# A change to a kernel

A Trainium2 kernel in Tile for eight cores. Each change is traced through the code before it is run; then its result is given, and at the end why.

## The inputs

From the reference program:

~~~python
kernel_name = 'mk_recurrent_d1_jaxref_r4_9406a7'
_drawn_inputs = setup_float32
def setup_float32(seed: int=0):
    np.random.seed(seed)
    _w = jnp.asarray
    def _L0_attn_setup():
        import jax, jax.numpy as jnp
        import numpy as np
        import math
        EMBED_DIM = 256
        NUM_HEADS = 16
        HEAD_DIM = EMBED_DIM // NUM_HEADS
        key = jax.random.key(0)
        ks = jax.random.split(key, 5)
        B, S, D = (2, 512, EMBED_DIM)
        s = 1.0 / math.sqrt(D)
        x = jax.random.normal(ks[0], (B, S, D), dtype=jnp.float32)
        W_qkv = jax.random.normal(ks[1], (3 * D, D), dtype=jnp.float32) * s
        b_qkv = jax.random.normal(ks[2], (3 * D,), dtype=jnp.float32) * 0.01
        W_out = jax.random.normal(ks[3], (D, D), dtype=jnp.float32) * s
        b_out = jax.random.normal(ks[4], (D,), dtype=jnp.float32) * 0.01
        return {'x': x, 'W_qkv': W_qkv, 'b_qkv': b_qkv, 'W_out': W_out, 'b_out': b_out}
    _L0_attn_in = _L0_attn_setup()
    def _L0_ffn_setup():
        import jax, jax.numpy as jnp
        import numpy as np
        B, S, H = (2, 1024, 256)
        I = 128
        E = 8
        TOPK = 2
        NGROUP = 2
        TOPK_GROUP = 1
        ROUTED_SCALE = 1.0
        def _silu(x):
            return x * jax.nn.sigmoid(x)
        key = jax.random.key(0)
        ks = jax.random.split(key, 9)
        def w(k, shape, s=0.05):
            return jax.random.normal(k, shape, dtype=jnp.float32) * s
        return {'hidden_states': jax.random.normal(ks[0], (B, S, H), dtype=jnp.float32), 'router_weight': w(ks[1], (E, H)), 'correction_bias': w(ks[2], (E,)), 'w_gate': w(ks[3], (E, H, I)), 'w_up': w(ks[4], (E, H, I)), 'w_down': w(ks[5], (E, I, H)), 'sw_gate': w(ks[6], (H, I)), 'sw_up': w(ks[7], (H, I)), 'sw_down': w(ks[8], (I, H))}
    _L0_ffn_in = _L0_ffn_setup()
    _d = {'L0_attn_x': _L0_attn_in['x'], 'L0_attn_W_qkv': _L0_attn_in['W_qkv'], 'L0_attn_b_qkv': _L0_attn_in['b_qkv'], 'L0_attn_W_out': _L0_attn_in['W_out'], 'L0_attn_b_out': _L0_attn_in['b_out'], 'L0_ffn_router_weight': _L0_ffn_in['router_weight'], 'L0_ffn_correction_bias': _L0_ffn_in['correction_bias'], 'L0_ffn_w_gate': _L0_ffn_in['w_gate'], 'L0_ffn_w_up': _L0_ffn_in['w_up'], 'L0_ffn_w_down': _L0_ffn_in['w_down'], 'L0_ffn_sw_gate': _L0_ffn_in['sw_gate'], 'L0_ffn_sw_up': _L0_ffn_in['sw_up'], 'L0_ffn_sw_down': _L0_ffn_in['sw_down']}
    _x0 = _d['L0_attn_x']
    _d['L0_attn_x'] = jax.random.normal(jax.random.fold_in(jax.random.key(0), 1), (4, 2048, 256), dtype=_x0.dtype)
    del _x0
    return _d
def setup_float32(seed=0):
    import zlib
    import numpy as np
    out = dict(_drawn_inputs(seed))
    spreads = {}
    factors = {'L0_attn_b_qkv': 35.608,
     'L0_attn_b_out': 44.359,
     'L0_ffn_correction_bias': 14.972,
     'L0_ffn_router_weight': 3.602}
    for name, (base, spread) in spreads.items():
        noise = np.random.default_rng([zlib.crc32(name.encode()), seed]).standard_normal(out[name].shape)
        drawn = base * np.exp(spread * noise) if base else spread * noise
        out[name] = jnp.asarray(drawn.astype(out[name].dtype))
    for name, factor in factors.items():
        out[name] = (out[name] * factor).astype(out[name].dtype)
    return out
def setup_inputs():
    return {k: jnp.asarray(v).astype(jnp.bfloat16) for k, v in setup_float32(0).items()}
~~~

## The kernel

This version passes the check below.

~~~python
import math
import ml_dtypes
import numpy as np
import concourse.bass as bass
import concourse.tile as tile
from concourse import mybir
F32 = mybir.dt.float32
BF = mybir.dt.bfloat16
ALU = mybir.AluOpType
AF = mybir.ActivationFunctionType
ENG = mybir.EngineType
NH = 16
CSHIFT = 24.0
WIN = [80, 112, 160, 272, 288, 352, 480, 720, 1000, 1408, 2048, 2048, 2048, 2048, 2048, 2048]
def input_shard_spec():
    return {"L0_attn_x": (("core_a", "core_b"), None, None)}
def _consts():
    bf = ml_dtypes.bfloat16
    pos = np.zeros((2, 4, 2048), np.float32)
    l = np.arange(2048)
    for half in range(2):
        vp = l if half == 0 else (l // 128) * 128 + 127 - (l % 128)
        pos[half, 0] = 1.0
        pos[half, 1] = vp & ~7
        pos[half, 2] = vp & 7
        pos[half, 3] = 1.0
    aug = np.zeros((3, 2, 4, 4, 32), np.float32)
    slopes = 2.0 ** (-np.arange(NH) / 2.0)
    for h in range(NH):
        g, hh = divmod(h, 4)
        s = np.float32(4.0 * slopes[h])
        sh = np.float32(bf(s))
        sm = np.float32(bf(s - sh))
        q, k = aug[:, 0, g, hh], aug[:, 1, g, hh]
        q[1, 16] = q[2, 17] = q[1, 18] = q[2, 19] = -1.0
        q[0, 20] = q[0, 21] = sh
        q[0, 22] = q[0, 23] = sm
        q[0, 24] = 1.0
        k[0, 16] = k[0, 17] = sh
        k[0, 18] = k[0, 19] = sm
        k[1, 20] = k[2, 21] = k[1, 22] = k[2, 23] = 1.0
        k[0, 24] = -4.0 * CSHIFT
    p = np.arange(128)
    dmat = np.abs(p[:, None] - p[None, :]).astype(np.float64)
    em = np.exp(-slopes[None, :, None] * dmat[:, None, :])
    ident = np.eye(128)
    sel = np.zeros((128, 128))
    for hh in range(4):
        sel[32 * hh + 16, 32 * hh : 32 * hh + 32] = 1.0
    vec = np.zeros((128, 2), np.float32)
    r = p % 32
    vec[:, 0] = np.where((r >= 16) & (r < 24), -1.0, 1.0)
    vec[:, 1] = np.where((r >= 16) & (r < 24), 0.0, 1.0)
    misc = np.concatenate([ident, sel], 1)
    return (pos.astype(bf), aug.reshape(3, 1024).astype(bf), em.reshape(128, 2048).astype(bf),
            misc.astype(bf), vec)
CHUNKS = [(0, 512), (512, 768), (768, 1024)]
GROUPS = [3, 2, 1, 0]
SUPERS = [[[3], [2], [1], [0]], [[3, 0], [2, 1]], [[3, 0], [2, 1]]]
NC = len(CHUNKS)
def _segments(h, c):
    w = WIN[h]
    q0, q1 = CHUNKS[c]
    out = []
    for kt in range(16):
        lo, hi = max(q0, 128 * kt - w), min(q1, 128 * kt + 128 + w)
        if lo >= hi:
            continue
        d0, d1 = 128 * kt, 128 * kt + 128
        for a, b, v in ((lo, min(hi, d0), 1), (max(lo, d0), min(hi, d1), 2), (max(lo, d1), hi, 0)):
            if a < b:
                out.append((kt, a, b, v))
    return out
def _banks(h, c):
    segs = _segments(h, c)
    diag, rest = [s for s in segs if s[3] == 2], [s for s in segs if s[3] != 2]
    banks, cur, fill, nd = [], [], 0, 0
    for kt, a, b, v in diag + rest:
        while a < b:
            n = min(b - a, 512 - fill)
            cur.append((fill, kt, a, a + n, v))
            fill += n
            nd += n if v == 2 else 0
            a += n
            if fill == 512:
                banks.append((h, cur, fill, nd, max(s[1] for s in cur)))
                cur, fill, nd = [], 0, 0
    if cur:
        banks.append((h, cur, fill, nd, max(s[1] for s in cur)))
    return sorted(banks, key=lambda b: (b[4] // 4 if c == 0 else 0, b[2] < 512, b[3] > 0))
def _items(gs, c):
    heads = [4 * g + hh for g in gs for hh in range(4)]
    per = {h: _banks(h, c) for h in heads}
    n = sum(len(p) for p in per.values())
    idx = dict.fromkeys(heads, 0)
    order, last = [], []
    while len(order) < n:
        best = min((h for h in heads if idx[h] < len(per[h])),
                   key=lambda h: (h % 4 in last[-2:], per[h][idx[h]][4] // 4 if c == 0 else 0, (idx[h] + 0.5) / len(per[h])))
        order.append(per[best][idx[best]])
        idx[best] += 1
        last.append(best % 4)
    return [sorted(order[i : i + 3], key=lambda b: -b[2]) for i in range(0, n, 3)]
class _Work:
    def __init__(self, keys, fn, ready=None, cost=0.5, urgent=False):
        self.keys, self.fn, self.ready, self.cost, self.urgent = keys, fn, ready or (lambda: True), cost, urgent
def kernel(tc, ins, outs):
    nc = tc.nc
    pos_np, aug_np, em_np, misc_np, vec_np = _consts()
    pos_d = nc.inline_tensor(pos_np, name="pos_rows")
    aug_d = nc.inline_tensor(aug_np, name="aug_rows")
    em_d = nc.inline_tensor(em_np, name="diag_decay")
    misc_d = nc.inline_tensor(misc_np, name="ident_sel")
    vec_d = nc.inline_tensor(vec_np, name="sign_vec")
    comb_d = nc.dram_tensor("comb_rows", [64, 128], BF)
    U32 = mybir.dt.uint32
    x_in = ins["L0_attn_x"]
    out = outs[0]
    v = nc.vector
    with tc.sbuf_pool(name="const", bufs=1) as cp, tc.sbuf_pool(name="work", bufs=1) as wp, \
            tc.psum_pool(name="ps", bufs=1) as pp, \
            tc.manual_schedule(engines={ENG.PE, ENG.Activation, ENG.DVE, ENG.SP, ENG.Pool}):
        T = lambda pool, shape, dt, name, **kw: pool.tile(shape, dt, name=name, **kw)
        W = lambda shape, dt, tag, bufs=2: wp.tile(shape, dt, name=tag, tag=tag, bufs=bufs)
        xs = [T(cp, [128, 4, 256], BF, f"x{i}") for i in range(4)]
        misc = T(cp, [128, 2, 128], BF, "misc")
        ident = misc[:, 0, :]
        sel4 = misc[:, 1, :].rearrange("p (h m) -> p h m", m=32)[:, :, 0]
        wn = W([128, 3, 512], BF, "P", 5)[:].rearrange("p a (b k) -> p (a b) k", b=2)
        posr = T(cp, [128, 2048], BF, "posr")
        augt = T(cp, [128, 2, 4, 128], BF, "augt")
        vec = T(cp, [128, 2], F32, "vec")
        bvb = T(cp, [128, 256], BF, "bvb")
        em = T(cp, [128, 16, 128], BF, "em")
        rw = T(cp, [8, 256], BF, "rw")
        cb = T(cp, [128, 8], BF, "cb")
        wo = T(cp, [128, 2, 256], BF, "wo")
        bob = T(cp, [128, 256], BF, "bob")
        wg = T(cp, [128, 9, 2, 128], BF, "wg")
        wu = T(cp, [128, 9, 2, 128], BF, "wu")
        wd = T(cp, [128, 9, 256], BF, "wd")
        wqk = T(cp, [128, 2, 2, 4, 4, 32], BF, "wqk")
        wv = T(cp, [128, 2, 256], BF, "wv")
        wop = T(cp, [128, 2, 4, 4, 32], BF, "wop")
        woT = T(cp, [128, 4, 256], BF, "woT")
        xnT = [T(cp, [128, 2, 512], BF, f"xnT{i}") for i in range(4)]
        xT = {}
        KT = [[T(cp, [128, 512], BF, f"KT{g}_{t}") for t in range(4)] for g in range(4)]
        QT = [[T(cp, [128, 3, 512], BF, f"QT{g}_{c}") for c in range(2)] for g in range(4)]
        V = [T(cp, [128, 4, 16, 18], BF, f"V{t}") for t in range(4)]
        gate = T(cp, [128, 8, 256], BF, "gate")
        xb = T(cp, [128, 8, 256], BF, "xb")
        hT = {}
        cbb = T(cp, [128, 8, 8, 128], BF, "cbb")
        stat = T(cp, [128, 16, 2], F32, "stat")
        mhalf = T(cp, [128, 4, 1], F32, "mhalf")
        On = [{} for _ in CHUNKS]
        rank = T(cp, [128, 8], F32, "rt_rank")
        ones = T(cp, [128, 128], BF, "ones")
        rwT = T(cp, [128, 2, 8], BF, "rwT")
        acc = pp.tile([128, 512], F32, name="acc")
        h_sp = nc.sync.partition_id() % 2
        h_act = nc.scalar.partition_id() % 2
        h_dve = v.partition_id() % 2
        def load_x(e, hv, lt):
            start = hv * (128 * (15 - lt)) + (1 - hv) * (128 * lt)
            e.dma_start(out=xs[lt // 4][:, lt % 4, :], in_=x_in[0, bass.ds(start, 128), :])
        nc.gpsimd.dma_start(out=misc[:], in_=misc_d[:, :].rearrange("p (a b) -> p a b", a=2))
        for lt in range(0, 3):
            load_x(nc.sync, h_sp, lt)
        nc.scalar.dma_start(out=wn[:, 0:4, :], in_=ins["L0_attn_W_qkv"][0:512, :].rearrange("(r p) k -> p r k", p=128))
        load_x(nc.scalar, h_act, 3)
        v.memset(wqk[:].bitcast(U32), 0)
        v.memset(posr[:, 0:512].bitcast(U32), 0)
        v.memset(acc[:], 0.0)
        nc.gpsimd.memset(augt[:].bitcast(U32), 0)
        nc.gpsimd.memset(mhalf[:], -0.5)
        nc.sync.dma_start(out=posr[0:4, 0:512], in_=pos_d[bass.ds(h_sp, 1), :, 0:512].rearrange("a r l -> (a r) l"))
        nc.gpsimd.dma_start(out=augt[0:3, :, :, :].rearrange("p a g m -> p (a g m)"), in_=aug_d[:, :])
        bq = ins["L0_attn_b_qkv"]
        for a in range(2):
            (nc.gpsimd if a else nc.sync).dma_start(
                out=augt[3:4, a, :, :].rearrange("p g (h m) -> p (g h) m", h=4)[:, :, 0:16],
                in_=bq[256 * a : 256 * a + 256].rearrange("(o gh d) -> o gh d", o=1, d=16))
        nc.scalar.dma_start(out=vec[:], in_=vec_d[:, :])
        nc.scalar.dma_start(out=em[:, 12:16, :], in_=em_d[:, 1536:2048].rearrange("p (h i) -> p h i", h=4))
        for lt in range(4, 8):
            load_x(nc.sync, h_sp, lt)
        nc.sync.dma_start(out=wn[:, 4:6, :], in_=ins["L0_attn_W_qkv"][512:768, :].rearrange("(r p) k -> p r k", p=128))
        nc.sync.dma_start(out=bvb[:], in_=bq[512:768].rearrange("(o d) -> o d", o=1).to_broadcast([128, 256]))
        nc.gpsimd.memset(posr[:, 512:2048].bitcast(U32), 0)
        for lt in range(8, 16):
            load_x(nc.sync, h_sp, lt)
        for t in range(4):
            nc.gpsimd.memset(V[t][:, :, :, 16:17], 1.0)
        nc.sync.dma_start(out=posr[0:4, 512:2048], in_=pos_d[bass.ds(h_sp, 1), :, 512:2048].rearrange("a r l -> (a r) l"))
        nc.sync.dma_start(out=em[:, 0:12, :], in_=em_d[:, 0:1536].rearrange("p (h i) -> p h i", h=12))
        nc.sync.dma_start(out=rw[:], in_=ins["L0_ffn_router_weight"][:, :])
        nc.sync.dma_start(out=cb[:], in_=ins["L0_ffn_correction_bias"][:].rearrange("(o e) -> o e", o=1).to_broadcast([128, 8]))
        for dst, big, small in ((wg, "w_gate", "sw_gate"), (wu, "w_up", "sw_up")):
            for k in range(2):
                nc.sync.dma_start(out=dst[:, 0:8, k, :], in_=ins["L0_ffn_" + big][:, 128 * k : 128 * k + 128, :].rearrange("e p i -> p e i"))
            nc.sync.dma_start(out=dst[:, 8, :, :], in_=ins["L0_ffn_" + small][:, :].rearrange("(k p) i -> p k i", p=128))
        nc.sync.dma_start(out=wd[:, 0:8, :], in_=ins["L0_ffn_w_down"][:, :, :].rearrange("e p h -> p e h"))
        nc.sync.dma_start(out=wd[:, 8, :], in_=ins["L0_ffn_sw_down"][:, :])
        nc.sync.dma_start(out=wo[:], in_=ins["L0_attn_W_out"][:, :].rearrange("(r p) k -> p r k", p=128))
        nc.sync.dma_start(out=bob[:], in_=ins["L0_attn_b_out"][:].rearrange("(o d) -> o d", o=1).to_broadcast([128, 256]))
        def ps_s(name="S"):
            return pp.tile([128, 3, 512], F32, name=name, tag="S", bufs=2)
        state = {"tail": False, "t": 0}
        def ps_m(name="m", dt=F32):
            if state["tail"]:
                return ps_s(name)[:, 0, :]
            return pp.tile([128, 512 if dt == F32 else 1024], dt, name=name, tag="m", bufs=1)[:]
        def keep_warm(n):
            m = ps_m("warm")
            for i in range(n):
                nc.tensor.matmul(m, wqk[:, 0, 0, 0, :, :].rearrange("p h m -> p (h m)"),
                                 wqk[:].rearrange("p a k g h m -> p (a k g h m)")[:, 0:512], start=True, stop=True)
        post = {}
        def later(n, fn):
            post.setdefault(state["t"] + n, []).append(fn)
        xns = {}
        sts = {}
        def ln_a(tb, js=range(4)):
            for j in js:
                if j == 0:
                    sts[tb] = W([128, 4, 6], F32, "st")
                v.bn_stats(sts[tb][:, j, :], xs[tb][:, j, :])
                v.bn_aggr(stat[:, 4 * tb + j, :], sts[tb][:, j, :])
            if 3 in js:
                blk = stat[:, 4 * tb : 4 * tb + 4, 1:2]
                v.tensor_scalar(blk, blk, 1e-5, None, ALU.add)
                nc.gpsimd.tensor_tensor(blk, blk, mhalf[:], ALU.pow)
        def ln_b(tb, js=range(4), eng=v):
            if 0 in js:
                xns[tb] = W([128, 4, 256], BF, "xn", 3)
            xn = xns[tb]
            for j in js:
                eng.tensor_scalar(xn[:, j, :], xs[tb][:, j, :], stat[:, 4 * tb + j, 0:1],
                                  stat[:, 4 * tb + j, 1:2], ALU.subtract, ALU.mult)
        def transpose_block(src, dst):
            pt = ps_m("pt", BF)
            pv = pt.rearrange("p (k j t) -> p k j t", k=2, j=4)
            for j in range(4):
                for k in range(2):
                    nc.tensor.transpose(pv[:, k, j, :], src[:, j, 128 * k : 128 * k + 128], ident)
            v.tensor_copy(dst if isinstance(dst, bass.AP) else dst[:], pv.rearrange("p k j t -> p k (j t)"))
        def transpose_raw(i):
            xT[i] = W([128, 4, 256], BF, "xn", 3)[:].rearrange("p a b -> p (a b)").rearrange("p (k n) -> p k n", k=2)
            transpose_block(xs[i], xT[i])
        def proj(a, g, tb, dst_ps):
            for k in range(2):
                nc.tensor.matmul(dst_ps, wqk[:, a, k, g, :, :].rearrange("p h m -> p (h m)"), xnT[tb][:, k, :],
                                 start=(k == 0), stop=False)
            nc.tensor.matmul(dst_ps, augt[:, a, g, :], posr[:, 512 * tb : 512 * tb + 512], start=False, stop=True)
        def proj_k(g, tb):
            ps = ps_m("pk")
            proj(1, g, tb, ps)
            v.tensor_copy(KT[g][tb][:], ps)
        def q_versions(q):
            v.tensor_scalar(q[:, 2, :], q[:, 0, :], vec[:, 1:2], None, ALU.mult)
            v.tensor_scalar(q[:, 1, :], q[:, 0, :], vec[:, 0:1], None, ALU.mult)
        def proj_q(g, c):
            ps = ps_m("pq")
            proj(0, g, c, ps)
            v.tensor_copy(QT[g][c][:, 0, :], ps)
            q_versions(QT[g][c])
        def proj_v(tb, jj, ps=None):
            ps = ps_m("pv") if ps is None else ps
            for j in (2 * jj, 2 * jj + 1):
                o = 256 * (j % 2)
                for k in range(2):
                    nc.tensor.matmul(ps[:, o : o + 256], xnT[tb][:, k, 128 * j : 128 * j + 128], wv[:, k, :],
                                     start=(k == 0), stop=(k == 1))
            v.tensor_tensor(
                V[tb][:, 2 * jj : 2 * jj + 2, :, 0:16], ps.rearrange("p (j h d) -> p j h d", j=2, h=16),
                bvb[:].rearrange("p (j h d) -> p j h d", j=1, h=16).to_broadcast([128, 2, 16, 16]), ALU.add)
        def prep_wo():
            pt = ps_m("pwo", BF)
            pv = pt.rearrange("p (g r n) -> p g r n", g=4, r=2)
            for g in range(4):
                for r in range(2):
                    nc.tensor.transpose(pv[:, g, r, :], wop[:, r, g, :, :].rearrange("p h m -> p (h m)"), ident)
            v.tensor_copy(woT[:], pv.rearrange("p g r n -> p g (r n)"))
        R = lambda n: T(cp, [128, 8, 8], F32, n)
        B8 = lambda ap: ap.to_broadcast([128, 8, 8])
        raw = T(cp, [128, 72], F32, "rt_raw")
        t0, sc, sf, mk, oh, oh2, wt = (R(f"rt{i}") for i in range(7))
        S1 = lambda n: T(cp, [128, 16, 1], F32, n)
        pA, pB, pC, pD, gsum = (S1(f"rg{i}") for i in range(5))
        gm = T(cp, [128, 8, 2], F32, "rt_gm")
        m1 = T(cp, [128, 8, 1], F32, "rt_m1")
        wtb = T(cp, [128, 64], BF, "rt_wtb")
        combT = T(cp, [64, 128], BF, "combT")
        rops = []
        class _Deferred:
            def __getattr__(self, name):
                return lambda *a, **k: rops.append(lambda: getattr(v, name)(*a, **k))
        dv = _Deferred()
        def router_a():
            pt = ps_m("prw", BF)
            for k in range(2):
                nc.tensor.transpose(pt[:, 8 * k : 8 * k + 8], rw[:, 128 * k : 128 * k + 128], ident[0:8, 0:8])
            v.tensor_copy(rwT[:].rearrange("p k e -> p (k e)"), pt[:, 0:16])
        def router_b():
            lg = ps_m("plg")
            for k in range(2):
                nc.tensor.matmul(lg[:, 64:72], ones[:], rwT[:, k, :], start=(k == 0), stop=(k == 1))
            for t in range(8):
                for k in range(2):
                    nc.tensor.matmul(lg[:, 8 * t : 8 * t + 8], xT[t // 4][:, k, 128 * (t % 4) : 128 * (t % 4) + 128],
                                     rwT[:, k, :], start=(k == 0), stop=(k == 1))
            v.tensor_copy(raw[:], lg[:, 0:72])
            mean8 = stat[:, 0:8, 0:1]
            rstd8 = stat[:, 0:8, 1:2]
            wsum = raw[:, 64:72].rearrange("p (o e) -> p o e", o=1).to_broadcast([128, 8, 8])
            v.tensor_tensor(t0[:], B8(mean8), wsum, ALU.mult)
            v.tensor_tensor(t0[:], raw[:, 0:64].rearrange("p (t e) -> p t e", t=8), t0[:], ALU.subtract)
            v.tensor_tensor(t0[:], t0[:], B8(rstd8), ALU.mult)
            later(1, lambda: nc.scalar.activation(sc[:], t0[:], AF.Tanh, scale=0.5))
            later(2, lambda: (router_c(), router_d(), router_e()))
        def router_c():
            dv.tensor_scalar(sc[:], sc[:], 0.5, 0.5, ALU.mult, ALU.add)
            cbf = cb[:].rearrange("p (o e) -> p o e", o=1).to_broadcast([128, 8, 8])
            dv.tensor_tensor(sf[:], sc[:], cbf, ALU.add)
            g4 = sf[:].rearrange("p t (g e) -> p (t g) e", g=2)
            e4 = [g4[:, :, i : i + 1] for i in range(4)]
            dv.tensor_tensor(pA[:], e4[0], e4[1], ALU.max)
            dv.tensor_tensor(pB[:], e4[0], e4[1], ALU.min)
            dv.tensor_tensor(pC[:], e4[2], e4[3], ALU.max)
            dv.tensor_tensor(pD[:], e4[2], e4[3], ALU.min)
            dv.tensor_tensor(gsum[:], pA[:], pC[:], ALU.max)
            dv.tensor_tensor(pA[:], pA[:], pC[:], ALU.min)
            dv.tensor_tensor(pB[:], pB[:], pD[:], ALU.max)
            dv.tensor_tensor(pA[:], pA[:], pB[:], ALU.max)
            dv.tensor_tensor(gsum[:], gsum[:], pA[:], ALU.add)
            gsv = gsum[:].rearrange("p (t g) o -> p t (g o)", g=2)
            dv.tensor_tensor(gm[:, :, 0:1], gsv[:, :, 0:1], gsv[:, :, 1:2], ALU.is_ge)
            dv.tensor_tensor(gm[:, :, 1:2], gsv[:, :, 0:1], gsv[:, :, 1:2], ALU.is_lt)
            dv.tensor_tensor(mk[:].rearrange("p t (g e) -> p t g e", g=2),
                            sf[:].rearrange("p t (g e) -> p t g e", g=2),
                            gm[:].rearrange("p t (g o) -> p t g o", o=1).to_broadcast([128, 8, 2, 4]), ALU.mult)
        def router_d():
            rk = rank[:].rearrange("p (o e) -> p o e", o=1).to_broadcast([128, 8, 8])
            def argmax(dst):
                dv.tensor_reduce(m1[:], mk[:], mybir.AxisListType.X, ALU.max)
                dv.tensor_tensor(dst[:], mk[:], B8(m1[:]), ALU.is_equal)
                dv.tensor_tensor(dst[:], dst[:], rk, ALU.mult)
                dv.tensor_reduce(m1[:], dst[:], mybir.AxisListType.X, ALU.max)
                dv.tensor_tensor(dst[:], B8(m1[:]), rk, ALU.is_equal)
            argmax(oh)
            dv.scalar_tensor_tensor(mk[:], oh[:], -1e30, mk[:], ALU.mult, ALU.add)
            argmax(oh2)
        def router_e():
            dv.tensor_tensor(oh[:], oh[:], oh2[:], ALU.add)
            dv.tensor_tensor(wt[:], oh[:], sc[:], ALU.mult)
            dv.tensor_reduce(m1[:], wt[:], mybir.AxisListType.X, ALU.add)
            dv.tensor_scalar(m1[:], m1[:], 1e-20, None, ALU.add)
            dv.reciprocal(m1[:], m1[:])
            dv.tensor_tensor(wt[:], wt[:], B8(m1[:]), ALU.mult)
            dv.tensor_scalar(wtb[:], wt[:].rearrange("p t e -> p (t e)"), 0.5, None, ALU.mult)
            rops.append(lambda: state.update(comb=True))
        def router_f():
            state["cbb"] = True
            pt2 = ps_m("prt", BF)
            nc.tensor.transpose(pt2[0:64, 0:128], wtb[:], ident)
            v.tensor_copy(combT[:], pt2[0:64, 0:128])
            nc.sync.dma_start(out=comb_d[:, :], in_=combT[:])
            nc.sync.dma_start(out=cbb[:].rearrange("p t e l -> p (t e l)"),
                              in_=comb_d[:, :].rearrange("(o a) l -> o (a l)", o=1).to_broadcast([128, 8192]))
            nc.gpsimd.tensor_scalar(wd[:, 8, :], wd[:, 8, :], 0.5, None, ALU.mult)
            nc.gpsimd.tensor_scalar(bob[:], bob[:], 0.5, None, ALU.mult)
            nc.gpsimd.tensor_scalar(
                wop[:, :, :, :, 0:16].rearrange("p r g h d -> p r (g h) d"),
                wo[:].rearrange("p r (gh d) -> p r gh d", d=16), 0.5, None, ALU.mult)
        def ffn_pair(q, es):
            cell = {}
            def unit(u, e):
                if q not in hT:
                    hT[q] = W([128, 9, 256], BF, "hT")
                if u == 0:
                    state["pairs"] = state.get("pairs", 0) + 1
                    cell["gu"] = W([128, 2, 2, 256], BF, "gu", 2)
                gu = cell["gu"]
                o = 256 * (q % 2)
                m = ps_m("fgu")
                for a, w in ((0, wg), (1, wu)):
                    for k in range(2):
                        nc.tensor.matmul(m[:, 256 * a : 256 * a + 256], w[:, e, k, :], xnT[q // 2][:, k, o : o + 256],
                                         start=(k == 0), stop=(k == 1))
                v.tensor_copy(gu[:, u, :, :], m.rearrange("p (a n) -> p a n", a=2))
                if u == len(es) - 1:
                    act()
            def act():
                n, e = len(es), es[0]
                gu = cell["gu"][:, 0:n, :, :]
                p = W([128, 2, 256], F32, "fp")[:, 0:n, :]
                nc.gpsimd.tensor_tensor(p, gu[:, :, 0, :], gu[:, :, 1, :], ALU.mult)
                if e < 8:
                    nc.gpsimd.tensor_tensor(
                        p.rearrange("p u (t l) -> p u t l", t=2), p.rearrange("p u (t l) -> p u t l", t=2),
                        cbb[:, 2 * q : 2 * q + 2, e : e + 2, :].rearrange("p t u l -> p u t l"), ALU.mult)
                th = W([128, 2, 256], F32, "ft")[:, 0:n, :]
                later(1, lambda: nc.scalar.activation(th, gu[:, :, 0, :], AF.Tanh, scale=0.5))
                def fin():
                    v.scalar_tensor_tensor(hT[q][:, e : e + n, :], th, 1.0, p, ALU.add, ALU.mult)
                    state[("h", q)] = state.get(("h", q), 0) + 1
                    state["pairs"] -= 1
                later(4, fin)
            return [(lambda u=u, e=e: unit(u, e),
                     (lambda: "gu" in cell) if u else (lambda: state.get("cbb") and state.get("pairs", 0) < 2)) for u, e in enumerate(es)]
        def ffn_down(q):
            cell = {}
            def part(j, s):
                if j == 0 and s == 0:
                    cell["y"] = W([128, 2, 256], BF, "ysb")
                if s == 0:
                    cell["m"] = ps_m("fd")
                m = cell["m"]
                for e in (range(5), range(5, 9))[s]:
                    nc.tensor.matmul(m[:, 0:256], hT[q][:, e, 128 * j : 128 * j + 128], wd[:, e, :],
                                     start=(e == 0), stop=(e == 8))
                state["held"] = s == 0
                if s == 0:
                    return
                y = cell["y"]
                v.tensor_copy(y[:, j, :], m[:, 0:256])
                if j == 1:
                    th = W([128, 2, 256], F32, "ft")
                    t = 2 * q
                    later(1, lambda: nc.scalar.activation(th[:], y[:], AF.Tanh, scale=0.5))
                    def fin():
                        v.scalar_tensor_tensor(gate[:, t : t + 2, :], th[:], 1.0, y[:], ALU.add, ALU.mult)
                        nc.gpsimd.tensor_tensor(xb[:, t : t + 2, :], gate[:, t : t + 2, :],
                                                bob[:].rearrange("p (o d) -> p o d", o=1).to_broadcast([128, 2, 256]), ALU.mult)
                        nc.gpsimd.tensor_tensor(xb[:, t : t + 2, :], xb[:, t : t + 2, :],
                                                xs[q // 2][:, t % 4 : t % 4 + 2, :], ALU.add)
                        later(5, lambda: state.update({("gate", q): True}))
                    later(3, fin)
            return [lambda j=j, s=s: part(j, s) for j in range(2) for s in range(2)]
        def emit_qk(item):
            S = ps_s()
            for b, (h, segs, fill, nd, top) in enumerate(item):
                g, hh = divmod(h, 4)
                r = slice(32 * hh, 32 * hh + 32)
                for (o, kt, a, z, ver) in segs:
                    c = a // 512
                    nc.tensor.matmul(S[:, b, o : o + z - a],
                                     KT[g][kt // 4][r, 128 * (kt % 4) : 128 * (kt % 4) + 128],
                                     QT[g][c][r, ver, a - 512 * c : z - 512 * c],
                                     start=True, stop=True, skip_group_check=True)
            return S
        def emit_exp(item, S):
            P = W([128, 3, 512], BF, "P", 5)
            b = 0
            while b < len(item):
                e = b + 1
                while e < len(item) and item[e][2] == item[b][2]:
                    e += 1
                f = item[b][2]
                nc.scalar.activation(P[:, b:e, 0:f], S[:, b:e, 0:f], AF.Exp, scale=0.25)
                b = e
            return P
        def emit_diag(item, P):
            for b, (h, segs, fill, nd, top) in enumerate(item):
                if nd:
                    pa = P[:, b, 0:nd].rearrange("p (k i) -> p k i", i=128)
                    v.tensor_tensor(pa, pa, em[:, h : h + 1, :].to_broadcast([128, nd // 128, 128]), ALU.mult)
        def emit_pv(st):
            for b, (h, segs, fill, nd, top) in enumerate(st["item"]):
                hh = h % 4
                for (o, kt, a, z, ver) in segs:
                    grp = st["grp"]
                    grp["left"][hh] -= 1
                    q0 = CHUNKS[st["c"]][0] - 256 * st["gs"].index(h // 4)
                    nc.tensor.matmul(acc[32 * hh : 32 * hh + 17, a - q0 : z - q0],
                                     V[kt // 4][:, kt % 4, h, 0:17], st["P"][:, b, o : o + z - a],
                                     start=not grp["started"][hh], stop=(grp["left"][hh] == 0), skip_group_check=True)
                    grp["started"][hh] = True
            if st["last"]:
                finish_group(st["gs"], st["c"])
        def finish_group(gs, c):
            o = W([128, 512], BF, "oa")
            v.tensor_copy(o[:], acc[:])
            cell = {}
            def den():
                m = ps_m("dn")
                for j in range(4):
                    nc.tensor.matmul(m[:, 4 * j : 4 * j + 4], o[:, 128 * j : 128 * j + 128], sel4, start=True, stop=True)
                rc = W([128, 16], F32, "rc")
                v.reciprocal(rc[:], m[:, 0:16])
                rb = cell["rb"] = W([128, 16, 32], BF, "rb")
                v.tensor_copy(rb[:], rc[:].rearrange("p (a o) -> p a o", o=1).to_broadcast([128, 16, 32]))
            def mul():
                m = ps_m("db")
                rb = cell["rb"][:].rearrange("p (j h) m -> p j (h m)", j=4)
                for j in range(4):
                    nc.tensor.matmul(m[:, 128 * j : 128 * j + 128], rb[:, j, :], ident, start=True, stop=True)
                on = On[c][SUPERS[c].index(gs)] = W([128, 512], BF, f"On{c}_{SUPERS[c].index(gs)}", 1)
                v.tensor_tensor(on[:], o[:], m, ALU.mult)
                if gs == SUPERS[c][-1]:
                    state[("on", c)] = True
            at = 1 if state.get("held") else 0
            fifo[at:at] = [_Work((), den, None, 0.15, True), _Work((), mul, None, 0.25, True)]
        obs = {}
        def out_tile(c, j):
            nt = (CHUNKS[c][1] - CHUNKS[c][0]) // 128
            if c not in obs:
                obs[c] = T(cp, [128, nt, 256], BF, f"ob{c}")
            t = CHUNKS[c][0] // 128 + j
            m = ps_m("op")
            for i, (g, sup, col) in enumerate((g, n, 256 * gs.index(g)) for n, gs in enumerate(SUPERS[c]) for g in gs):
                nc.tensor.matmul(m[:, 0:256], On[c][sup][:, col + 128 * j : col + 128 * j + 128], woT[:, g, :],
                                 start=(i == 0), stop=(i == 3))
            tmp = W([128, 256], BF, "et")
            v.tensor_tensor(tmp[:], m[:, 0:256], gate[:, t, :], ALU.mult)
            slot = h_dve * (nt - 1 - j) + (1 - h_dve) * j
            v.tensor_tensor(obs[c][:, bass.ds(slot, 1), :].rearrange("p o d -> p (o d)"), tmp[:], xb[:, t, :], ALU.add)
            if j == nt - 1:
                gather(c, obs[c])
        def gather(c, ob):
            q0, q1 = CHUNKS[c]
            nt = (q1 - q0) // 128
            every = {c: cp.tile([128, 8192], BF, name=f"every{c}", tag="every", bufs=1)}
            ev = every[c][:, 0 : 2048 * nt].rearrange("p (r f) -> p r f", r=8)
            with tc.collective(replica_groups=[list(range(8))], shared_outs=[ev], sems=1) as cc:
                (recv,) = cc.sems
                cc.remote_dma_broadcast_einops(ev, ob[:].rearrange("p j d -> p (j d)"), remote_sem=recv,
                                               repeat="R p f -> S p R f")
                cc.wait_inc(recv, 16, acquire=[ev])
            ev = ev.rearrange("p (b h) (j d) -> p h b j d", h=2, j=nt)
            for half in range(2):
                lo = q0 if half == 0 else 2048 - q1
                eng = nc.scalar if c == NC - 1 and half else nc.sync
                for b in range(4):
                    eng.dma_start(out=out[b, lo : lo + q1 - q0, :].rearrange("(j p) d -> p j d", p=128), in_=ev[:, half, b])
        steps = []
        for c in range(NC):
            for gs in SUPERS[c]:
                items = _items(gs, c)
                grp = {"left": [0] * 4, "started": [False] * 4}
                for it in items:
                    for (h, segs, fill, nd, top) in it:
                        grp["left"][h % 4] += len(segs)
                for n, it in enumerate(items):
                    steps.append({"item": it, "gs": gs, "c": c, "grp": grp, "last": n == len(items) - 1})
        def needs(st):
            ks = {("q", g, CHUNKS[st["c"]][0] // 512) for g in st["gs"]}
            for (h, segs, fill, nd, top) in st["item"]:
                for s in segs:
                    ks.add(("k", h // 4, s[1] // 4))
                    ks.add(("v", s[1] // 4))
            return ks
        dve_fifo, fifo = [], []
        add = lambda keys, fn, ready=None, cost=0.5: fifo.append(_Work(keys, fn, ready, cost))
        done = set()
        def run(w):
            w.fn()
            done.update(w.keys)
        def ln_ready(tb):
            return lambda: ("ln", tb) in done
        for jj in range(2):
            add([("v", 0)], lambda jj=jj: proj_v(0, jj), None, 0.55)
        for j in range(2, 4):
            dve_fifo.append(_Work([], lambda j=j: ln_a(2, [j])))
        for j in range(4):
            dve_fifo.append(_Work([("ln", 2)] if j == 3 else [], lambda j=j: ln_b(2, [j])))
        for j in range(4):
            dve_fifo.append(_Work([], lambda j=j: ln_a(3, [j])))
        dve_fifo.append(_Work([("ln", 3)], lambda: ln_b(3, eng=nc.gpsimd)))
        for tb in range(1, 4):
            add([], lambda tb=tb: transpose_block(xns[tb], xnT[tb]), ln_ready(tb), 0.45)
            add([("k", 3, tb)], lambda tb=tb: proj_k(3, tb), ln_ready(tb), 0.8)
            for jj in range(2):
                add([("v", tb)], lambda tb=tb, jj=jj: proj_v(tb, jj), ln_ready(tb), 0.55)
        for g in (2, 1, 0):
            add([("q", g, 0)], lambda g=g: proj_q(g, 0), None, 0.8)
            for tb in range(4):
                add([("k", g, tb)], lambda g=g, tb=tb: proj_k(g, tb), None, 0.8)
            if g == 2:
                for i in range(2):
                    add([], lambda i=i: transpose_raw(i), None, 0.45)
                add([], router_a, None, 0.1)
                add([], router_b, None, 0.5)
            if g == 0:
                add([], router_f, lambda: state.get("comb"), 0.1)
        add([], prep_wo, lambda: state.get("cbb"), 0.45)
        def ffn(q):
            for es in ((0, 1), (2, 3), (4, 5), (6, 7), (8,)):
                for f, rd in ffn_pair(q, es):
                    add([("ffn", q)], f, rd, 0.55)
            for f in ffn_down(q):
                add([("ffn", q)], f, lambda: state.get(("h", q)) == 5, 0.6)
        def outs_of(c):
            q0, q1 = CHUNKS[c]
            for j in range((q1 - q0) // 128):
                add([], lambda j=j: out_tile(c, j), lambda: state.get(("on", c)) and all(state.get(("gate", q)) for q in range(q0 // 256, q1 // 256)), 0.55)
        for g in GROUPS:
            add([("q", g, 1)], lambda g=g: proj_q(g, 1), None, 0.8)
        ffn(0)
        ffn(1)
        outs_of(0)
        ffn(2)
        outs_of(1)
        ffn(3)
        outs_of(2)
        total = sum(w.cost for w in fifo)
        spent = [0.0]
        def pop(q=fifo):
            for i, w in enumerate(q):
                if w.ready():
                    q.pop(i)
                    run(w)
                    if q is fifo and not w.urgent:
                        spent[0] += w.cost
                    return True
            return False
        def force(keys):
            while any(k in w.keys for w in fifo for k in keys):
                while not fifo[0].ready() and dve_fifo:
                    pop(dve_fifo)
                pop()
        ln_a(0)
        pw = [ps_s("pw0"), ps_s("pw1")]
        for a in range(2):
            for k in range(2):
                b16 = pw[a][:, k, :].bitcast(BF)
                for r in range(2):
                    nc.tensor.transpose(b16[:, 128 * r : 128 * r + 128], wn[:, 2 * a + r, 128 * k : 128 * k + 128], ident)
        for a in range(2):
            for k in range(2):
                nc.scalar.copy(wqk[:, a, k, :, :, 0:16],
                               pw[a][:, k, :].bitcast(BF)[:, 0:256].rearrange("p (g h d) -> p g h d", g=4, h=4))
        keep_warm(5)
        ln_a(1, [0, 1])
        ln_b(0)
        ptx = [pw[a][:, 2, :].bitcast(BF) for a in range(2)]
        for k in range(2):
            for j in range(4):
                nc.tensor.transpose(ptx[k][:, 128 * j : 128 * j + 128], xns[0][:, j, 128 * k : 128 * k + 128], ident)
        v.tensor_copy(xnT[0][:, 0, :], ptx[0][:, 0:512])
        nc.scalar.copy(xnT[0][:, 1, :], ptx[1][:, 0:512])
        ln_a(1, [2, 3])
        ln_a(2, [0, 1])
        keep_warm(1)
        pqk = [ps_s("pqk0"), ps_s("pqk1")]
        q = QT[3][0]
        proj(0, 3, 0, pqk[0][:, 0, :])
        nc.scalar.copy(q[:, 0, :], pqk[0][:, 0, :])
        proj(1, 3, 0, pqk[1][:, 0, :])
        nc.scalar.copy(KT[3][0][:], pqk[1][:, 0, :])
        q_versions(q)
        done.update([("q", 3, 0), ("k", 3, 0)])
        keep_warm(3)
        steps[0]["S"] = emit_qk(steps[0]["item"])
        ln_b(1)
        done.add(("ln", 1))
        b16 = ps_m("pwv", BF)
        for k in range(2):
            for r in range(2):
                nc.tensor.transpose(b16[:, 256 * k + 128 * r : 256 * k + 128 * r + 128], wn[:, 4 + r, 128 * k : 128 * k + 128], ident)
        v.tensor_copy(wv[:].rearrange("p k n -> p (k n)"), b16[:, 0:512])
        for e in range(8):
            nc.gpsimd.memset(rank[:, e : e + 1], float(8 - e))
        nc.gpsimd.memset(ones[:], 1.0)
        nc.gpsimd.memset(wop[:].bitcast(U32), 0)
        pend = []
        def flush_pv(limit):
            n = 0
            while pend and n < limit:
                st = pend.pop(0)
                emit_pv(st)
                n += 1
                if st["last"]:
                    break
        n = len(steps)
        def cost_of(st):
            act, per = 0.05, {}
            for b in st["item"]:
                act += 0.03 + b[2] / 1200
                per[b[0]] = per.get(b[0], 0) + sum(0.04 + (s[3] - s[2]) / 1950 for s in b[1])
            return max(0.03, act - 2 * max(per.values()) - 0.25)
        starts = [0.0]
        for st in steps:
            starts.append(starts[-1] + cost_of(st))
        due = {}
        for t, st in enumerate(steps):
            for k in needs(st):
                due.setdefault(k, t - 3 if k[0] != "v" else t - 1)
        for q, c in ((0, 0), (1, 0), (2, 1), (3, 2)):
            due[("ffn", q)] = max(t for t, st in enumerate(steps) if st["c"] == c) - (8 if c == 2 else 4)
        def rate(t):
            best, cum = 0.0, 0.0
            for w in fifo:
                cum += w.cost
                d = min([due.get(k, n - 2) for k in w.keys] + [n - 2])
                best = max(best, cum / max(0.5, starts[max(d, t)] - starts[t]))
            return best
        credit = 0.0
        for t in range(n):
            state["t"] = t
            st = steps[t]
            st["P"] = emit_exp(st["item"], st["S"])
            for fn in post.pop(t, []):
                fn()
            if t + 1 < n:
                force({k for k in needs(steps[t + 1]) if k[0] != "v"})
                steps[t + 1]["S"] = emit_qk(steps[t + 1]["item"])
            if t >= 2:
                pend.append(steps[t - 2])
            if fifo and fifo[0].urgent:
                pop()
            else:
                credit += cost_of(st) * rate(t)
                before = spent[0]
                if fifo and credit > 0:
                    pop()
                    credit -= spent[0] - before
                if spent[0] == before:
                    keep_warm(2)
                credit = min(credit, 1.0)
            if t >= 1:
                emit_diag(steps[t - 1]["item"], steps[t - 1]["P"])
            pop(dve_fifo)
            if t < 7:
                pop(dve_fifo)
            for fn in rops[:2]:
                fn()
            del rops[:2]
            if len(pend) >= 2:
                force({k for st in pend[:2] for k in needs(st)})
                flush_pv(2)
        emit_diag(steps[n - 1]["item"], steps[n - 1]["P"])
        pend.extend(steps[n - 2 :])
        while pend:
            flush_pv(9)
        state["tail"] = True
        t = n
        while fifo or post:
            state["t"] = t
            for fn in post.pop(t, []):
                fn()
            pop()
            t += 1
~~~

## The check

Each version is built for the chip and then run in the instruction-level simulator with its race detector on. The run must end, and the outputs must be finite and agree with the reference within bounds. A version can fail by a data race, a semaphore race, a deadlock, NaN or inf, wrong values, a read of memory that it has not written, or a refusal by the build. The simulator fills memory that was never written with NaN and refuses most reads of bytes that still belong to an earlier tile. Tile gives a tile its slot at its first write; tiles of one tag take their slots in the order in which the code first writes them, while other ready work may be reordered; a deadlock over slots is found when the kernel is built. The race detector takes semaphore waits and drains, with what follows from them, as order. Queue order serves between TensorE's matmuls and transposes, except in the row-tile case below; on another engine it does not order a compute instruction's write after an earlier compute instruction's read, whatever the distance. It also counts as data races, when nothing orders them, two engines on one PSUM bank and 32-partition quadrant, reads included; two matmuls from different row tiles of one tiling mode into one bank and quadrant; and two Pool instructions in which different Q7 cores both read or both write the same 16 partitions, the cores being counted from each operand's start partition. A wait on an engine's compute instruction covers its earlier compute instructions. Most reads of SBUF or PSUM bytes last written under another tensor's name are refused, padding included.

## Change 1, to the kernel above

~~~diff
--- before.py
+++ after.py
@@ -490,6 +490,7 @@
                     nc.tensor.matmul(m[:, 4 * j : 4 * j + 4], o[:, 128 * j : 128 * j + 128], sel4, start=True, stop=True)
                 rc = W([128, 16], F32, "rc")
                 v.reciprocal(rc[:], m[:, 0:16])
+                cell["t"] = state["t"] + 2
                 rb = cell["rb"] = W([128, 16, 32], BF, "rb")
                 v.tensor_copy(rb[:], rc[:].rearrange("p (a o) -> p a o", o=1).to_broadcast([128, 16, 32]))
             def mul():
@@ -502,7 +503,9 @@
                 if gs == SUPERS[c][-1]:
                     state[("on", c)] = True
             at = 1 if state.get("held") else 0
-            fifo[at:at] = [_Work((), den, None, 0.15, True), _Work((), mul, None, 0.25, True)]
+            t0 = state["t"]
+            fifo[at:at] = [_Work((), den, lambda: state["t"] >= t0 + 2, 0.15, True),
+                           _Work((), mul, lambda: cell.get("t", 1 << 30) <= state["t"], 0.25, True)]
         obs = {}
         def out_tile(c, j):
             nt = (CHUNKS[c][1] - CHUNKS[c][0]) // 128
@@ -687,9 +690,8 @@
         due = {}
         for t, st in enumerate(steps):
             for k in needs(st):
-                due.setdefault(k, t - 3 if k[0] != "v" else t - 1)
-        for q, c in ((0, 0), (1, 0), (2, 1), (3, 2)):
-            due[("ffn", q)] = max(t for t, st in enumerate(steps) if st["c"] == c) - (8 if c == 2 else 4)
+                due.setdefault(k, t - 5 if k[0] != "v" else t - 2)
+        due[("ffn", 3)] = n - 10
         def rate(t):
             best, cum = 0.0, 0.0
             for w in fifo:
@@ -709,8 +711,10 @@
                 steps[t + 1]["S"] = emit_qk(steps[t + 1]["item"])
             if t >= 2:
                 pend.append(steps[t - 2])
-            if fifo and fifo[0].urgent:
-                pop()
+            urgent = [w for w in fifo if w.urgent and w.ready()]
+            if urgent and not state.get("held"):
+                fifo.remove(urgent[0])
+                run(urgent[0])
             else:
                 credit += cost_of(st) * rate(t)
                 before = spent[0]
~~~

### Trace

1. Hunks, in order.
   - In `den`, `cell["t"] = state["t"] + 2` stores a Python step number. No tile is touched.
   - In `finish_group`, a local `t0` appears. `den` becomes ready at `t0 + 2`, and `mul` two steps after `den`. This moves the users of tags `m` (PSUM, bufs=1), `oa`, `rc`, `rb` and `On{c}_{i}`.
   - `due`: k and q keys get `t - 5`, v keys `t - 2`. The ffn deadlines for q=0, 1, 2 go, and ffn 3 is due at `n - 10`. Only `rate` reads these.
   - Main loop: the first ready urgent work anywhere in `fifo` runs, unless `state["held"]`. Otherwise the credit branch runs.

2. Names and order between the two works. Does the new `t0` clobber the router tile `t0`? It is local to `finish_group`, and the router functions read the one in `kernel`, so no. Can `mul` run before `den`? Its test is `cell.get("t", 1 << 30) <= state["t"]`, which is false until `den` stores the value. `cell["rb"]` therefore exists when `mul` reads it.

3. Lifetimes of `oa` (bufs=2). `o` is read by `den` and then by `mul`, which now comes at least four steps after `finish_group`. The shortest group is chunk 0, group 0: windows 80 to 272, about 13 banks, so about four items. Two `oa` tiles can be live there. A third would need another group end inside the same window, and the next super (chunk 1, [3, 0]) has well over ten items. `rc` and `rb` are written once per group with bufs=2, and each `On` tag is written once. No slot trouble at these tags.

4. Accumulator. `v.tensor_copy(o[:], acc[:])` still stands inside `finish_group`, ahead of the next group's PV matmuls. The delay moves only readers of `o`, so nothing new touches `acc`.

5. Tail. After the loop `t` still advances while `fifo` is non-empty, so the time tests come true for the last group. In `force`, when `fifo[0]` is an unready `den`, `pop()` takes the first ready item after it. No endless loop shows.

6. The `m` slot. `ps_m` outside the tail gives tag `m` with bufs=1. `ffn_down.part` takes it at s=0 (`cell["m"] = ps_m("fd")`), sets `state["held"]`, and uses it again at s=1 in a later pop. The slot frees only after the `v.tensor_copy` of s=1. Any `ps_m` first write emitted between the two halves must wait for that release. On the PE queue it would stand before the s=1 matmuls that lead to the release. Under `tc.manual_schedule` PE keeps the emitted order, so such an interleaving is a slot cycle. The question is whether the new scheduling can place one there.

7. First way, urgent work. Suppose `finish_group` runs at the end of step T with nothing held, giving `fifo = [den, mul, ...]`.
   - T+1: `den` is not ready, so the else branch runs. `pop()` skips both and may take a down part with s=0. Held becomes True and `fifo = [den, mul, s1, ...]`.
   - T+2: `den` is ready, but `not state.get("held")` is false, so the else branch runs `pop()`. That scans from index 0 and finds `den` ready. `den` runs and calls `ps_m("dn")` while `fd` is live.

   The guard does not cover this `pop()`. The same pattern holds at T+3 and T+4 for `mul`. In the earlier code an urgent entry at index 0 ran on the next step, before any s=0 could slip in. The insertion rule `at = 1 if state.get("held")` protects only a hold that is already open.

8. How often the window meets an s=0. Rough step counts are about 54 for chunk 0 (group ends near 22, 41, 50, 54) and about 30 for each of the others. FFN work begins around step 50. About five group ends fall in the FFN period, giving ten gaps. Eight s=0 parts lie in roughly 64 steps. At least one meeting is likelier than not, though these counts are estimates.

9. Second way, `keep_warm`. In the else branch, `if spent[0] == before: keep_warm(2)` calls `ps_m("warm")` without testing held. That fires while held if credit is not positive after s=0 has cost 0.6.
   - Before: ffn 0 and 1 were due four steps before the end of chunk 0, near step 50. About 70 works stood ahead of that date. The denominator in `rate` fell to its 0.5 floor, credit sat at its cap of 1.0, and a pop followed every step.
   - After: the far deadline is `n - 10`. Past the early k and q works, about 41 units of cost remain over about 80 steps, or near 0.5 credit per step against works of 0.55 to 0.8. Credit must then fall to zero or below on some steps, roughly one in six or seven. The urgent branch also adds no credit.

   Eight holds each risk one such step directly after s=0. The removed ffn deadlines are what kept this path closed.

10. A third route, briefly. `out_tile` entries ahead of a later ffn's down parts can turn ready during a hold, since `pop()` takes the first ready item. That needs the gate or `on` flag to flip at that exact step, and the delayed `mul` moves the flip. It is a smaller risk of the same kind.

11. Values and races. The order of DVE and PE data flow per tile is tracked by Tile, and no operand shape changes. Early works only move, and `force` still makes k, q and v before use. No new read of unwritten bytes is seen.

12. Weighing. The one fault that stands is a second first write of tag `m` between the two halves of `part`, reached by `pop()` taking a ready `den` or `mul`, or by `keep_warm` at spent credit. Neither is guarded. Whether a given step lands there depends on bank counts estimated here, so it is probable and not certain. The forecast is a slot deadlock found at the build.

Verdict before the run: it deadlocks (chance of passing: 36 in 100).

### Result

The version deadlocked.

~~~text
concourse.bass_interp.DeadlockException: Deadlock detected!
Tile db_1762 (needed by I-1763, InstMatmult from kernel.py::500) is waiting for a slot of tag 'm' of pool 'ps' (bufs=1); all of that tag's slots are held by fd_1718.
If the tiles on a line above must be live at the same time, raise bufs= for their tag or give some of them another tag.
Core 0, ins I-1764, InstMatmult from kernel.py::500 deadlocked waiting for instruction I-1763, InstMatmult from kernel.py::500 to start in instruction I-1764
Core 0, ins I-1765, InstMatmult from kernel.py::500 deadlocked waiting for instruction I-1764, InstMatmult from kernel.py::500 to start in instruction I-1765
Core 0, ins I-1768, InstTensorTensor from kernel.py::502 deadlocked waiting for instruction I-1763, InstMatmult from kernel.py::500 to complete in instruction I-1768
Core 0, ins I-1768, InstTensorTensor from kernel.py::502 deadlocked waiting for instruction I-1765, InstMatmult from kernel.py::500 to complete in instruction I-1768
Core 0, ins I-1768, InstTensorTensor from kernel.py::502 deadlocked waiting for instruction I-1766, Inst
~~~

## Trying a fix

Step 7 found this in its `mul` form: lines 500 and 502 are the `mul` matmuls and product, and `db_1762` awaits the `m` slot held by `fd_1718` from `ffn_down`. The message is cut at I-1766. The s=1 half must run first; step 9's `keep_warm` is the same slip.

~~~diff
--- before.py
+++ after.py
@@ -616,4 +616,6 @@
                     q.pop(i)
                     run(w)
+                    if q is fifo and state.get("held"):
+                        q.insert(0, q.pop(i))
                     if q is fifo and not w.urgent:
                         spent[0] += w.cost
@@ -722,5 +724,5 @@
                     pop()
                     credit -= spent[0] - before
-                if spent[0] == before:
+                if spent[0] == before and not state.get("held"):
                     keep_warm(2)
                 credit = min(credit, 1.0)
~~~

After an s=0 half, its s=1 work stands at index 0 and is ready, so every `pop()`, also in `force` and the tail, takes it before `den`, `mul` or `out_tile`; `at = 1` stays correct. `keep_warm` no longer enters a hold. No tile or byte is added. An urgent work may wait a few steps longer, with two `oa` and `rb` slots. A second fault from the moved schedule remains possible, but none was found. Chance of passing: 85 in 100.

The patched version passed the check.

The run confirms that closing the hold on `m` at both places removes the deadlock and leaves the check clean; the patched version was not run on a chip. It does not test the two hunks apart, so the `keep_warm` guard is not proven needed. The patch cures the fault and keeps the change. It gives up a possible warm-up during a hold and, at times, a prompt `den` or `mul`. The code shows no other place to mend.

## Why change 1 failed

The rule comes from the code and the message: no other first write of a one-slot tag may be emitted between the two halves of the work that holds its slot, because under `tc.manual_schedule` PE keeps the emitted order.

Before the change, an urgent entry at index 0 ran on the next step, before an s=0 could slip in, and `at = 1` put it behind an s=1 already waiting.

On a chip. The build stops while the instructions are being ordered, so no program exists and nothing reaches a chip.

The trace in hindsight. The forecast was right; step 7 decided it, the result being its `mul` case. Step 3, "about 13 banks, so about four items": chunk 0, group 0 has 3+3+4+5 = 15 banks, five items. Step 9, "The removed ffn deadlines are what kept this path closed", is not shown by either run: the message names `mul`, not a warm-up, and the patched version guards `keep_warm(2)`. Its rate, "roughly one in six or seven", was a guess. The result settles the doubt in step 12 about whether a meeting occurs. Step 10's `out_tile` route is closed in the patched version, where s=1 stands first; the message does not show whether the failing version met it.

To carry over. When a change delays queued work with a readiness test, check every path that pops the queue, not only the newly guarded one, and every call beside the queue that takes the same tag, for a first write of a one-slot tag between the two halves of work that holds it.
